# A change to a kernel

A Trainium2 kernel in Tile for eight cores. Each change is traced through the code before it is run; then its result is given, and at the end why.

## The inputs

From the reference program:

~~~python
kernel_name = 'mk_decoder_preln_d1_seqx_r2_ff607e'
~~~

The reference program's inputs, by name, type and shape, before any split over the cores:

~~~text
x: bfloat16 [16, 256, 512]
ctx_1024: bfloat16 [16, 256, 512]
L0_attn_W_in: bfloat16 [2048, 512]
L0_attn_conv_w: bfloat16 [1024, 4]
L0_attn_conv_b: bfloat16 [1024]
L0_attn_W_xproj: bfloat16 [33, 1024]
L0_attn_A_log: bfloat16 [16]
L0_attn_D_param: bfloat16 [1024]
L0_attn_W_out: bfloat16 [512, 1024]
L0_xattn_Wq: bfloat16 [512, 512]
L0_xattn_bq: bfloat16 [512]
L0_xattn_Wk: bfloat16 [512, 512]
L0_xattn_bk: bfloat16 [512]
L0_xattn_Wv: bfloat16 [512, 512]
L0_xattn_bv: bfloat16 [512]
L0_xattn_Wo: bfloat16 [512, 512]
L0_xattn_bo: bfloat16 [512]
L0_ffn_Wr: bfloat16 [512, 8]
L0_ffn_br: bfloat16 [8]
L0_ffn_W1: bfloat16 [8, 512, 2048]
L0_ffn_b1: bfloat16 [8, 2048]
L0_ffn_W2: bfloat16 [8, 2048, 512]
L0_ffn_b2: bfloat16 [8, 512]
~~~

## The kernel

This version passes the check below.

~~~python
import concourse.bass as bass
import concourse.tile as tile
from concourse import mybir
from concourse.libnrt import PhysicalAddress, get_dma_mask_from_physical, logical_to_physical_core_id
from concourse.masks import make_identity
ALL = ("core_a", "core_b", "hbm")
F32 = mybir.dt.float32
BF = mybir.dt.bfloat16
I32 = mybir.dt.int32
U32 = mybir.dt.uint32
OP = mybir.AluOpType
AF = mybir.ActivationFunctionType
X = mybir.AxisListType.X
GROUPS = [list(range(8))]
CAP = 615
def input_shard_spec():
    s = {"x": (ALL, None, None), "ctx_1024": (ALL, None, None)}
    s["L0_ffn_W1"] = (ALL, None, None)
    s["L0_ffn_W2"] = (ALL, None, None)
    s["L0_ffn_b1"] = (ALL, None)
    s["L0_ffn_b2"] = (ALL, None)
    return s
def kernel(tc, ins, outs):
    nc = tc.nc
    V, S, G, T = nc.vector, nc.scalar, nc.gpsimd, nc.tensor
    out = outs[0]
    cnt = [0]
    def evac(o, i):
        cnt[0] += 1
        if cnt[0] % 2:
            V.tensor_copy(out=o, in_=i)
        else:
            S.copy(out=o, in_=i)
    def bc(ap, axis, n):
        a = ap.unsqueeze(axis)
        sh = list(a.shape)
        sh[axis] = n
        return a.broadcast_to(sh)
    main = tc.sbuf_pool(name="main", bufs=1)
    dram = tc.tile_pool(name="dram", bufs=1, space=bass.MemoryType.DRAM)
    with main as mp, dram as dp:
        midp = tc.sbuf_pool(name="mid", bufs=1)
        mid = midp.__enter__()
        ident = mp.tile([128, 128], BF, name="ident")
        make_identity(nc, ident[:])
        ones = mp.tile([1, 512], BF, name="ones")
        G.memset(ones[:], 1.0)
        ones128 = mp.tile([128, 128], BF, name="ones128")
        G.memset(ones128[:], 1.0)
        zer = mid.tile([128, 2048], BF, name="zer")
        G.memset(zer[:], 0.0)
        ustrict = mp.tile([128, 128], BF, name="ustrict")
        G.affine_select(out=ustrict[:], in_=ones128[:], pattern=[[1, 128]], compare_op=OP.is_gt, fill=0.0,
                        base=0, channel_multiplier=-1)
        bmask = mid.tile([128, 8, 32], F32, name="bmask")
        G.memset(bmask[:], 1.0)
        G.affine_select(out=bmask[:], in_=bmask[:], pattern=[[-16, 8], [0, 32]], compare_op=OP.is_ge, fill=0.0,
                        base=0, channel_multiplier=1)
        G.affine_select(out=bmask[:], in_=bmask[:], pattern=[[16, 8], [0, 32]], compare_op=OP.is_ge, fill=0.0,
                        base=15, channel_multiplier=-1)
        sel = mid.tile([128, 8, 32], F32, name="sel")
        G.memset(sel[:], 0.0)
        G.tensor_copy(out=sel[:, :, 15:16], in_=bmask[:, :, 0:1])
        cmask = mid.tile([128, 2, 256], F32, name="cmask")
        G.memset(cmask[:], 1.0)
        G.affine_select(out=cmask[:], in_=cmask[:], pattern=[[-128, 2], [1, 256]], compare_op=OP.is_ge, fill=0.0,
                        base=0, channel_multiplier=-1)
        iota8 = mp.tile([128, 8], F32, name="iota8")
        G.iota(iota8[:], pattern=[[1, 8]], base=0, channel_multiplier=0, allow_small_or_imprecise_dtypes=True)
        iotab = mp.tile([128, 128], BF, name="iotab")
        G.iota(iotab[:], pattern=[[1, 128]], base=1, channel_multiplier=0, allow_small_or_imprecise_dtypes=True)
        iota16 = mp.tile([128, 16], F32, name="iota16")
        G.iota(iota16[:], pattern=[[1, 16]], base=1, channel_multiplier=0, allow_small_or_imprecise_dtypes=True)
        thr6 = mp.tile([128, 6], F32, name="thr6")
        G.iota(thr6[:], pattern=[[128, 6]], base=1, channel_multiplier=0, allow_small_or_imprecise_dtypes=True)
        G.memset(thr6[:, 5:6], float(CAP + 1))
        vals = mp.tile([128, 32, 6], F32, name="vals")
        G.iota(vals[:, :, 0], pattern=[[0, 32]], base=0, channel_multiplier=1, allow_small_or_imprecise_dtypes=True)
        G.iota(vals[:, :, 1].rearrange("p (r j) -> p r j", j=4), pattern=[[1, 8], [0, 4]], base=0,
               channel_multiplier=0, allow_small_or_imprecise_dtypes=True)
        G.iota(vals[:, :, 2].rearrange("p (r j) -> p r j", j=4), pattern=[[0, 8], [1, 4]], base=0,
               channel_multiplier=0, allow_small_or_imprecise_dtypes=True)
        G.memset(vals[:, :, 3], 1.0)
        xs = mid.tile([128, 4, 512], BF, name="xs")
        nc.sync.dma_start(out=xs[:], in_=ins["x"][:, :, :].rearrange("b t d -> (b t) d").rearrange("(p j) d -> p j d", j=4))
        b1 = mp.tile([128, 16], BF, name="b1")
        b2 = mp.tile([1, 512], BF, name="b2")
        bqk = mid.tile([128, 2, 4], BF, name="bqk")
        bvo = mid.tile([1, 2, 512], BF, name="bvo")
        Wr = mp.tile([128, 4, 8], BF, name="Wr")
        br = mp.tile([1, 8], BF, name="br")
        WoutT = mid.tile([128, 8, 512], BF, name="WoutT")
        WqT = mid.tile([128, 4, 512], BF, name="WqT")
        WkT = mid.tile([128, 4, 512], BF, name="WkT")
        WvT = mid.tile([128, 4, 512], BF, name="WvT")
        WoT = mid.tile([128, 4, 512], BF, name="WoT")
        x1 = mid.tile([128, 4, 512], F32, name="x1")
        kT = mid.tile([128, 4, 512], BF, name="kT")
        vaug = mid.tile([128, 4, 16, 33], BF, name="vaug")
        ydr = [dp.tile([4096, 256], BF, name=f"ydr{h}") for h in range(2)]
        xall = dp.tile([4096, 512], BF, name="xall")
        def ln(dst, src_tiles, pool):
            mv = pool.tile([128, 4, 2], F32, name="mv")
            for j in range(4):
                st = pool.tile([128, 6], F32, name="st")
                V.bn_stats(out=st[:], in_=src_tiles(j))
                V.bn_aggr(out=mv[:, j, :], in_=st[:])
            rs = pool.tile([128, 4], F32, name="rs")
            lv = pool.tile([128, 4], F32, name="lv")
            V.tensor_scalar(out=lv[:], in0=mv[:, :, 1], scalar1=1e-5, scalar2=None, op0=OP.add)
            S.activation(out=rs[:], in_=lv[:], func=AF.Ln)
            S.activation(out=rs[:], in_=rs[:], func=AF.Exp, scale=-0.5)
            for j in range(4):
                V.tensor_scalar(out=dst[:, j, :], in0=src_tiles(j), scalar1=mv[:, j, 0:1], scalar2=rs[:, j:j + 1],
                                op0=OP.subtract, op1=OP.mult)
        def act_T(dstT, src, ps, natural):
            for j0 in (0, 2):
                tp = ps.tile([128, 2, 4, 128], BF, name="tp")
                for jj in range(2):
                    for k in range(4):
                        T.transpose(out=tp[:, jj, k, :], in_=src[:, j0 + jj, k * 128:(k + 1) * 128], identity=ident[:])
                if natural:
                    for jj in range(2):
                        evac(dstT[:, :, (j0 + jj) * 128:(j0 + jj + 1) * 128], tp[:, jj])
                else:
                    for jj in range(2):
                        evac(dstT[:].rearrange("d k (p j) -> d k p j", j=4)[:, :, :, j0 + jj], tp[:, jj])
        def w_T(dst, raw, ntiles, nk, ps):
            kk = 8 // ntiles
            for k in range(0, nk, kk):
                tp = ps.tile([128, kk, ntiles, 128], BF, name="tp")
                for q in range(kk):
                    for o in range(ntiles):
                        T.transpose(out=tp[:, q, o, :], in_=raw[:, o, (k + q) * 128:(k + q + 1) * 128], identity=ident[:])
                evac(dst[:, k:k + kk, :], tp[:].rearrange("p k o q -> p k (o q)"))
        with tc.sbuf_pool(name="pa", bufs=1) as pa, tc.sbuf_pool(name="raw", bufs=6) as raw, tc.psum_pool(name="psA", bufs=1) as psA0, \
                tc.psum_pool(name="psT", bufs=2) as psT, tc.psum_pool(name="psM", bufs=4) as psM:
            Winr = []
            for h in range(4):
                Winr.append(raw.tile([128, 4, 512], BF, name="raw"))
                nc.sync.dma_start(out=Winr[h][:],
                                  in_=ins["L0_attn_W_in"][512 * h:512 * h + 512, :].rearrange("(o p) d -> p o d", p=128))
            cw = pa.tile([128, 8, 4], BF, name="cw")
            S.dma_start(out=cw[:], in_=ins["L0_attn_conv_w"][:, :].rearrange("(c p) k -> p c k", p=128))
            cbb = pa.tile([128, 8], BF, name="cbb")
            Db = pa.tile([128, 8], BF, name="Db")
            with nc.allow_non_contiguous_dma(reason="small"):
                S.dma_start(out=cbb[:], in_=ins["L0_attn_conv_b"][:].rearrange("(c p) -> p c", p=128))
                S.dma_start(out=Db[:], in_=ins["L0_attn_D_param"][:].rearrange("(c p) -> p c", p=128))
            alb = pa.tile([128, 1], BF, name="alb")
            with nc.allow_non_contiguous_dma(reason="small"):
                for i in range(8):
                    S.dma_start(out=alb[16 * i:16 * i + 16, :], in_=ins["L0_attn_A_log"][:].rearrange("(s o) -> s o", o=1))
            Wxr = pa.tile([33, 1024], BF, name="Wxr")
            S.dma_start(out=Wxr[:], in_=ins["L0_attn_W_xproj"][:, :])
            ctr = pa.tile([128, 4, 512], BF, name="ctr")
            nc.sync.dma_start(out=ctr[:], in_=ins["ctx_1024"][:, :, :].rearrange("b t d -> (b t) d").rearrange("(i p) d -> p i d", p=128))
            Woutr = []
            for h in range(2):
                Woutr.append(raw.tile([128, 2, 1024], BF, name="raw"))
                nc.sync.dma_start(out=Woutr[h][:], in_=ins["L0_attn_W_out"][256 * h:256 * h + 256, :].rearrange("(o p) d -> p o d", p=128))
            Wqr = []
            for i, n in enumerate(("Wk", "Wv", "Wq", "Wo")):
                Wqr.append(raw.tile([128, 4, 512], BF, name="raw"))
                nc.sync.dma_start(out=Wqr[i][:], in_=ins["L0_xattn_" + n][:, :].rearrange("(o p) d -> p o d", p=128))
            with nc.allow_non_contiguous_dma(reason="small"):
                S.dma_start(out=b1[:], in_=ins["L0_ffn_b1"][0].rearrange("(c p) -> p c", p=128))
                S.dma_start(out=bqk[:, 0, :], in_=ins["L0_xattn_bq"][:].rearrange("(c p) -> p c", p=128))
                S.dma_start(out=bqk[:, 1, :], in_=ins["L0_xattn_bk"][:].rearrange("(c p) -> p c", p=128))
                S.dma_start(out=Wr[:], in_=ins["L0_ffn_Wr"][:, :].rearrange("(k p) e -> p k e", p=128))
            S.dma_start(out=b2[:], in_=ins["L0_ffn_b2"][:, :])
            S.dma_start(out=bvo[:, 0, :], in_=ins["L0_xattn_bv"][:].rearrange("(o d) -> o d", o=1))
            S.dma_start(out=bvo[:, 1, :], in_=ins["L0_xattn_bo"][:].rearrange("(o d) -> o d", o=1))
            S.dma_start(out=br[:], in_=ins["L0_ffn_br"][:].rearrange("(o d) -> o d", o=1))
            for h in range(8):
                nc.sync.dma_start(out=ydr[h % 2][h // 2 * 1024:(h // 2 + 1) * 1024, :].rearrange("(p j) d -> p (j d)", j=8), in_=zer[:])
            xn = pa.tile([128, 4, 512], BF, name="xn")
            ln(xn, lambda j: xs[:, j, :], pa)
            xnT = pa.tile([128, 4, 512], BF, name="xnT")
            act_T(xnT, xn, psT, natural=False)
            WinT = pa.tile([128, 4, 2048], BF, name="WinT")
            for h in range(4):
                w_T(WinT[:, :, 512 * h:512 * h + 512], Winr[h], 4, 4, psT)
            diag = pa.tile([128, 8, 4, 128], BF, name="diag")
            cwf = pa.tile([128, 8, 4], F32, name="cwf")
            G.tensor_copy(out=cwf[:], in_=cw[:])
            for c in range(8):
                for k in range(4):
                    G.tensor_scalar(out=diag[:, c, k, :], in0=ident[:], scalar1=cwf[:, c, k:k + 1], scalar2=None, op0=OP.mult)
            cb = pa.tile([128, 8], F32, name="cb")
            V.tensor_copy(out=cb[:], in_=cbb[:])
            Dp = pa.tile([128, 8], F32, name="Dp")
            V.tensor_copy(out=Dp[:], in_=Db[:])
            Ac = pa.tile([128, 1], F32, name="Ac")
            S.activation(out=Ac[:], in_=alb[:], func=AF.Exp)
            V.tensor_scalar(out=Ac[:], in0=Ac[:], scalar1=-1.0, scalar2=None, op0=OP.mult)
            xp = pa.tile([128, 8, 2, 260], BF, name="xp")
            V.memset(xp[:, :, :, 0:4], 0.0)
            sz = pa.tile([128, 8, 512], BF, name="sz")
            xc = pa.tile([128, 8, 512], BF, name="xc")
            for c in range(8):
                ps = psM.tile([128, 512], F32, name="mm")
                for k in range(4):
                    T.matmul(ps[:], lhsT=WinT[:, k, c * 128:(c + 1) * 128], rhs=xnT[:, k, :], start=k == 0, stop=k == 3)
                V.tensor_copy(out=xp[:, c, :, 4:260], in_=ps[:].rearrange("p (b t) -> p b t", b=2))
                ps2 = psM.tile([128, 512], F32, name="mm")
                for k in range(4):
                    T.matmul(ps2[:].rearrange("p (b t) -> p b t", b=2), lhsT=diag[:, c, k, :], rhs=xp[:, c, :, 1 + k:257 + k],
                             start=k == 0, stop=k == 3)
                S.activation(out=xc[:, c, :], in_=ps2[:], func=AF.Silu, bias=cb[:, c:c + 1])
            for c in range(8):
                ps = psM.tile([128, 512], F32, name="mm")
                for k in range(4):
                    T.matmul(ps[:], lhsT=WinT[:, k, 1024 + c * 128:1024 + (c + 1) * 128], rhs=xnT[:, k, :], start=k == 0, stop=k == 3)
                S.activation(out=sz[:, c, :], in_=ps[:], func=AF.Silu)
            tpx = psT.tile([128, 8, 64], BF, name="tp")
            for c in range(8):
                T.transpose(out=tpx[:, c, 0:33], in_=Wxr[:, c * 128:(c + 1) * 128], identity=ident[0:33, 0:33])
            Wx = pa.tile([128, 8, 3, 128], BF, name="Wx")
            for w in range(2):
                V.tensor_copy(out=Wx[:, :, w, :].rearrange("p c (i s) -> p c i s", i=8), in_=bc(tpx[:, :, 16 * w:16 * w + 16], 2, 8))
            V.tensor_copy(out=Wx[:, :, 2, :], in_=tpx[:, :, 32:33].broadcast_to([128, 8, 128]))
            psd = []
            for w in (2, 0, 1):
                ps = psM.tile([128, 512], F32, name="mm")
                for c in range(8):
                    T.matmul(ps[:], lhsT=Wx[:, c, w, :], rhs=xc[:, c, :], start=c == 0, stop=c == 7)
                psd.append(ps)
            pdt, pB, pC = psd
            dt = pa.tile([128, 512], F32, name="dt")
            V.tensor_scalar(out=dt[:], in0=pdt[:], scalar1=20.0, scalar2=None, op0=OP.min)
            S.activation(out=dt[:], in_=dt[:], func=AF.Exp)
            S.activation(out=dt[:], in_=dt[:], func=AF.Ln, bias=1.0)
            V.tensor_scalar(out=dt[:], in0=dt[:], scalar1=0.001, scalar2=0.1, op0=OP.max, op1=OP.min)
            la = pa.tile([128, 512], F32, name="la")
            V.tensor_scalar(out=la[:], in0=dt[:], scalar1=Ac[:, 0:1], scalar2=-20.0, op0=OP.mult, op1=OP.max)
            zf = pa.tile([128, 256], F32, name="zf")
            G.memset(zf[:], 0.0)
            cum = pa.tile([128, 512], F32, name="cum")
            an = pa.tile([128, 2], F32, name="an")
            tmp = pa.tile([128, 256], F32, name="tmp")
            eL = pa.tile([128, 512], F32, name="eL")
            eR = pa.tile([128, 512], F32, name="eR")
            for b in range(2):
                bs = slice(b * 256, b * 256 + 256)
                V.tensor_tensor_scan(out=cum[:, bs], data0=la[:, bs], data1=zf[:], initial=0.0, op0=OP.add, op1=OP.add)
                V.tensor_tensor(out=tmp[:], in0=cum[:, bs], in1=sel[:].rearrange("p i u -> p (i u)"), op=OP.mult)
                V.tensor_reduce(out=an[:, b:b + 1], in_=tmp[:], axis=X, op=OP.add)
                V.tensor_scalar(out=eL[:, bs], in0=cum[:, bs], scalar1=an[:, b:b + 1], scalar2=40.0, op0=OP.subtract, op1=OP.min)
                V.tensor_scalar(out=eR[:, bs], in0=cum[:, bs], scalar1=an[:, b:b + 1], scalar2=-40.0, op0=OP.subtract, op1=OP.max)
            S.activation(out=eL[:], in_=eL[:], func=AF.Exp)
            S.activation(out=eR[:], in_=eR[:], func=AF.Exp, scale=-1.0)
            Bb = pa.tile([128, 512], F32, name="Bb")
            V.tensor_tensor(out=Bb[:], in0=pB[:], in1=dt[:], op=OP.mult)
            V.tensor_scalar(out=Bb[:], in0=Bb[:], scalar1=-10.0, scalar2=10.0, op0=OP.max, op1=OP.min)
            Rm = pa.tile([128, 512], BF, name="Rm")
            V.tensor_tensor(out=Rm[:], in0=Bb[:], in1=eR[:], op=OP.mult)
            Lm = pa.tile([128, 512], BF, name="Lm")
            for b in range(2):
                bs = slice(b * 256, b * 256 + 256)
                G.tensor_tensor(out=eL[:, bs], in0=eL[:, bs], in1=bmask[:].rearrange("p i u -> p (i u)"), op=OP.mult)
            V.tensor_tensor(out=Lm[:], in0=pC[:], in1=eL[:], op=OP.mult)
            MT = pa.tile([128, 2, 2, 256], BF, name="MT")
            for b in range(2):
                for kt in range(2):
                    ps = psM.tile([128, 512], F32, name="mm")
                    T.matmul(ps[:, 0:256], lhsT=Rm[:, b * 256 + kt * 128:b * 256 + kt * 128 + 128], rhs=Lm[:, b * 256:b * 256 + 256],
                             start=True, stop=True)
                    V.tensor_tensor(out=MT[:, b, kt, :], in0=ps[:, 0:256], in1=cmask[:, kt, :], op=OP.mult)
            xct = pa.tile([128, 4, 1024], BF, name="xct")
            for i in range(4):
                tp = psT.tile([128, 8, 128], BF, name="tp")
                for c in range(8):
                    T.transpose(out=tp[:, c, :], in_=xc[:, c, i * 128:(i + 1) * 128], identity=ident[:])
                evac(xct[:, i, :], tp[:].rearrange("p c q -> p (c q)"))
            for h in range(2):
                w_T(WoutT[:, :, 256 * h:256 * h + 256], Woutr[h], 2, 8, psT)
            y2 = sz
            for c in range(8):
                ps = psM.tile([128, 512], F32, name="mm")
                for b in range(2):
                    T.matmul(ps[:, b * 256:b * 256 + 256], lhsT=xct[:, 2 * b, c * 128:(c + 1) * 128], rhs=MT[:, b, 0, :], start=True, stop=False)
                    T.matmul(ps[:, b * 256 + 128:b * 256 + 256], lhsT=xct[:, 2 * b + 1, c * 128:(c + 1) * 128], rhs=MT[:, b, 1, 128:256], start=False, stop=True)
                V.tensor_tensor(out=sz[:, c, :], in0=ps[:], in1=sz[:, c, :], op=OP.mult)
                V.scalar_tensor_tensor(out=y2[:, c, :], in0=xc[:, c, :], scalar=Dp[:, c:c + 1], in1=sz[:, c, :], op0=OP.mult, op1=OP.add)
            for j in range(4):
                ps = psM.tile([128, 512], F32, name="mm")
                for c in range(8):
                    T.matmul(ps[:], lhsT=y2[:, c, :].rearrange("p (t j) -> p t j", j=4)[:, :, j], rhs=WoutT[:, c, :], start=c == 0, stop=c == 7)
                V.tensor_tensor(out=x1[:, j, :], in0=ps[:], in1=xs[:, j, :], op=OP.add)
            for dst, i in ((WkT, 0), (WvT, 1), (WqT, 2), (WoT, 3)):
                w_T(dst, Wqr[i], 4, 4, psT)
            ctT = pa.tile([128, 4, 512], BF, name="ctT", tag="xn")
            act_T(ctT, ctr, psT, natural=True)
            bkf = pa.tile([128, 4], F32, name="bkf")
            V.tensor_copy(out=bkf[:], in_=bqk[:, 1, :])
            for m in range(4):
                ps = psM.tile([128, 512], F32, name="mm")
                for k in range(4):
                    T.matmul(ps[:], lhsT=WkT[:, k, m * 128:(m + 1) * 128], rhs=ctT[:, k, :], start=k == 0, stop=k == 3)
                S.activation(out=kT[:, m, :], in_=ps[:], func=AF.Identity, bias=bkf[:, m:m + 1])
            G.memset(vaug[:, :, :, 32:33], 1.0)
            for i in range(4):
                ps = psM.tile([128, 512], F32, name="mm")
                for k in range(4):
                    T.matmul(ps[:], lhsT=ctT[:, k, i * 128:(i + 1) * 128], rhs=WvT[:, k, :], start=k == 0, stop=False)
                T.matmul(ps[:], lhsT=ones[:, 0:128], rhs=bvo[:, 0, :], start=False, stop=True)
                V.tensor_copy(out=vaug[:, i, :, 0:32], in_=ps[:].rearrange("p (h d) -> p h d", d=32))
        with tc.sbuf_pool(name="late", bufs=1, side="right") as lp:
            W1 = lp.tile([128, 4, 2048], BF, name="W1")
            W2 = lp.tile([128, 16, 512], BF, name="W2")
            x2 = lp.tile([128, 4, 512], F32, name="x2")
            nc.sync.dma_start(out=W1[:], in_=ins["L0_ffn_W1"][0].rearrange("(k p) h -> p k h", p=128))
            nc.sync.dma_start(out=W2[:], in_=ins["L0_ffn_W2"][0].rearrange("(k p) h -> p k h", p=128))
            with tc.sbuf_pool(name="pb", bufs=1) as pb, tc.sbuf_pool(name="pe", bufs=4) as pe:
                x1n = pb.tile([128, 4, 512], BF, name="x1n")
                ln(x1n, lambda j: x1[:, j, :], pb)
                x1nT = pb.tile([128, 4, 512], BF, name="x1nT")
                qT = pb.tile([128, 4, 512], BF, name="qT")
                bqf = pb.tile([128, 4], F32, name="bqf")
                isq = 1.0 / (32.0 ** 0.5)
                V.tensor_scalar(out=bqf[:], in0=bqk[:, 0, :], scalar1=isq, scalar2=None, op0=OP.mult)
                cc = pb.tile([128, 4, 512], BF, name="cc")
                ccT = pb.tile([128, 4, 512], BF, name="ccT")
                with tc.psum_pool(name="psT2", bufs=2) as psT, tc.psum_pool(name="psM2", bufs=2) as psM:
                    act_T(x1nT, x1n, psT, natural=False)
                    for m in range(4):
                        ps = psM.tile([128, 512], F32, name="mm")
                        for k in range(4):
                            T.matmul(ps[:], lhsT=WqT[:, k, m * 128:(m + 1) * 128], rhs=x1nT[:, k, :], start=k == 0, stop=k == 3)
                        S.activation(out=qT[:, m, :], in_=ps[:], func=AF.Identity, bias=bqf[:, m:m + 1], scale=isq)
                with tc.psum_pool(name="psS", bufs=2) as psS, tc.psum_pool(name="psO", bufs=1) as psO:
                    for b in range(2):
                        for half in range(2):
                            po = [psO.tile([128, 8, 64], F32, name=f"po{qt}_{half}") for qt in range(2)]
                            for hg in (2 * half, 2 * half + 1):
                                for rp in range(2):
                                    sc = psS.tile([128, 2, 512], F32, name="sc")
                                    for kt in range(2):
                                        for ri in range(2):
                                            r = rp * 2 + ri
                                            T.matmul(sc[:, ri, kt * 256:kt * 256 + 256],
                                                     lhsT=kT[32 * r:32 * r + 32, hg, b * 256 + kt * 128:b * 256 + kt * 128 + 128],
                                                     rhs=qT[32 * r:32 * r + 32, hg, b * 256:b * 256 + 256], start=True, stop=True)
                                    ex = pe.tile([128, 2, 512], BF, name="ex")
                                    S.activation(out=ex[:], in_=sc[:], func=AF.Exp)
                                    for ri in range(2):
                                        h = hg * 4 + rp * 2 + ri
                                        for qt in range(2):
                                            for kt in range(2):
                                                T.matmul(po[qt][:, h % 8, 0:33], lhsT=ex[:, ri, kt * 256 + qt * 128:kt * 256 + qt * 128 + 128],
                                                         rhs=vaug[:, 2 * b + kt, h, :], start=kt == 0, stop=kt == 1)
                            for qt in range(2):
                                rec = pe.tile([128, 8], F32, name="rec")
                                V.reciprocal(out=rec[:], in_=po[qt][:, :, 32])
                                V.tensor_tensor(out=cc[:, 2 * b + qt, half * 256:half * 256 + 256].rearrange("p (h d) -> p h d", d=32),
                                                in0=po[qt][:, :, 0:32], in1=bc(rec[:], 2, 32), op=OP.mult)
                with tc.psum_pool(name="psT3", bufs=2) as psT, tc.psum_pool(name="psM3", bufs=4) as psM:
                    act_T(ccT, cc, psT, natural=True)
                    for j in range(4):
                        ps = psM.tile([128, 512], F32, name="mm")
                        for m in range(4):
                            T.matmul(ps[:], lhsT=ccT[:, m, :].rearrange("p (t j) -> p t j", j=4)[:, :, j], rhs=WoT[:, m, :], start=m == 0, stop=False)
                        T.matmul(ps[:], lhsT=ones[:, 0:128], rhs=bvo[:, 1, :], start=False, stop=True)
                        V.tensor_tensor(out=x2[:, j, :], in0=ps[:], in1=x1[:, j, :], op=OP.add)
            midp.__exit__(None, None, None)
            with tc.sbuf_pool(name="pc", bufs=1) as pc:
                x3 = pc.tile([128, 4, 512], BF, name="x3")
                gx = pc.tile([128, 8, 4], F32, name="gx")
                gm = pc.tile([128, 8, 4], F32, name="gm")
                with tc.psum_pool(name="psT4", bufs=2) as psT, tc.psum_pool(name="psM4", bufs=1) as psM:
                    ln(x3, lambda j: x2[:, j, :], pc)
                    x3T = pc.tile([128, 4, 512], BF, name="x3T")
                    act_T(x3T, x3, psT, natural=True)
                    pl = psM.tile([128, 4, 8], F32, name="pl")
                    for j in range(4):
                        for k in range(4):
                            T.matmul(pl[:, j, :], lhsT=x3T[:, k, j * 128:(j + 1) * 128], rhs=Wr[:, k, :], start=k == 0, stop=False)
                        T.matmul(pl[:, j, :], lhsT=ones[:, 0:128], rhs=br[:], start=False, stop=True)
                    lg = pc.tile([128, 4, 8], F32, name="lg")
                    V.tensor_copy(out=lg[:], in_=pl[:])
                    mx = pc.tile([128, 4, 8], F32, name="mx")
                    mi = pc.tile([128, 4, 8], U32, name="mi")
                    for j in range(4):
                        V.max(out=mx[:, j, :], in_=lg[:, j, :])
                        V.max_index(out=mi[:, j, :], in_max=mx[:, j, :], in_values=lg[:, j, :])
                    lm = pc.tile([128, 4, 8], F32, name="lm")
                    V.tensor_tensor(out=lm[:], in0=mx[:], in1=mx[:, :, 0:1].broadcast_to([128, 4, 8]), op=OP.subtract)
                    S.activation(out=lm[:], in_=lm[:], func=AF.Exp)
                    sm = pc.tile([128, 4], F32, name="sm")
                    V.tensor_reduce(out=sm[:], in_=lm[:], axis=X, op=OP.add)
                    V.reciprocal(out=sm[:], in_=sm[:])
                    g2 = pc.tile([128, 4, 2], F32, name="g2")
                    V.tensor_tensor(out=g2[:], in0=lm[:, :, 0:2], in1=bc(sm[:], 2, 2), op=OP.mult)
                    mif = pc.tile([128, 4, 2], F32, name="mif")
                    V.tensor_copy(out=mif[:], in_=mi[:, :, 0:2])
                    ge2 = pc.tile([128, 2, 8, 4], F32, name="ge2")
                    for k in range(2):
                        V.tensor_tensor(out=ge2[:, k], in0=bc(iota8[:], 2, 4), in1=bc(mif[:, :, k], 1, 8), op=OP.is_equal)
                        V.tensor_tensor(out=ge2[:, k], in0=ge2[:, k], in1=bc(g2[:, :, k], 1, 8), op=OP.mult)
                    V.tensor_tensor(out=gx[:], in0=ge2[:, 0], in1=ge2[:, 1], op=OP.add)
                with tc.collective(replica_groups=GROUPS, shared_outs=[gm[:], xall[:]], sems=2) as cl:
                    sg, sx = cl.sems
                    n1 = cl.remote_dma_broadcast_einops(gm[:], gx[:], remote_sem=sg, rearrange="R P S F -> S P R F")
                    n2 = cl.remote_dma_broadcast_einops(xall[:, :].rearrange("(q j) d -> q (j d)", j=4), x3[:].rearrange("p j d -> p (j d)"),
                                                        remote_sem=sx, repeat="R p c -> S (R p) c")
                    cl.wait_inc(sg, n1, acquire=[gm[:]])
                    cl.wait_inc(sx, n2, acquire=[xall[:]])
                psC = tc.psum_pool(name="psC", bufs=1)
                with psC as psC:
                    g = gm[:].rearrange("p r j -> p (r j)")
                    lo = pc.tile([128, 1], F32, name="lo")
                    V.memset(lo[:], 0.0)
                    for it in range(4):
                        step = 16.0 ** -(it + 1)
                        th = pc.tile([128, 16], F32, name=f"th{it}")
                        V.tensor_scalar(out=th[:], in0=iota16[:], scalar1=step, scalar2=lo[:, 0:1], op0=OP.mult, op1=OP.add)
                        cmp = pc.tile([128, 16, 32], BF, name=f"cmp{it}")
                        V.tensor_tensor(out=cmp[:], in0=bc(g, 1, 16), in1=bc(th[:], 2, 32), op=OP.is_ge)
                        pk = psC.tile([128, 16, 32], F32, name="pk")
                        T.matmul(pk[:].rearrange("p a b -> p (a b)"), lhsT=ones128[:], rhs=cmp[:].rearrange("p a b -> p (a b)"), start=True, stop=True)
                        ct = pc.tile([128, 16], F32, name=f"ct{it}")
                        V.tensor_reduce(out=ct[:], in_=pk[:], axis=X, op=OP.add)
                        V.scalar_tensor_tensor(out=ct[:], in0=ct[:], scalar=CAP - 0.5, in1=th[:], op0=OP.is_ge, op1=OP.mult)
                        mt = pc.tile([128, 1], F32, name=f"mt{it}")
                        V.tensor_reduce(out=mt[:], in_=ct[:], axis=X, op=OP.max)
                        lo2 = pc.tile([128, 1], F32, name=f"lo{it}")
                        V.tensor_tensor(out=lo2[:], in0=mt[:], in1=lo[:], op=OP.max)
                        lo = lo2
                    hi = pc.tile([128, 1], F32, name="hi")
                    V.tensor_scalar(out=hi[:], in0=lo[:], scalar1=16.0 ** -4, scalar2=None, op0=OP.add)
                    V.tensor_scalar(out=lo[:], in0=lo[:], scalar1=1e-30, scalar2=None, op0=OP.max)
                    cls = pc.tile([128, 2, 32], F32, name="cls")
                    V.tensor_scalar(out=cls[:, 0, :], in0=g, scalar1=hi[:, 0:1], scalar2=None, op0=OP.is_ge)
                    V.scalar_tensor_tensor(out=cls[:, 1, :], in0=g, scalar=lo[:, 0:1], in1=cls[:, 0, :], op0=OP.is_ge, op1=OP.subtract)
                    rsum = pc.tile([128, 16], BF, name="rsum")
                    with nc.allow_low_precision(reason="counts up to 4"):
                        V.tensor_reduce(out=rsum[:], in_=cls[:].rearrange("p a (r j) -> p (a r) j", j=4), axis=X, op=OP.add)
                    pp = psC.tile([128, 2, 16], F32, name="pp")
                    T.matmul(pp[:, 0, :], lhsT=ustrict[:], rhs=rsum[:], start=True, stop=True)
                    T.matmul(pp[:, 1, :], lhsT=ones128[:], rhs=rsum[:], start=True, stop=True)
                    xsn = pc.tile([128, 64], F32, name="xsn")
                    zc = pc.tile([128, 64], F32, name="zc")
                    V.memset(zc[:], 0.0)
                    cf = cls[:].rearrange("p a c -> p (a c)")
                    V.tensor_tensor_scan(out=xsn[:], data0=cf, data1=zc[:], initial=0.0, op0=OP.add, op1=OP.add)
                    V.tensor_tensor(out=xsn[:], in0=xsn[:], in1=cf, op=OP.subtract)
                    tot = pc.tile([128, 16], F32, name="tot")
                    V.tensor_copy(out=tot[:], in_=pp[:, 1, :])
                    sct = pc.tile([128, 16], F32, name="sct")
                    V.tensor_tensor_scan(out=sct[:], data0=tot[:], data1=zc[:, 0:16], initial=0.0, op0=OP.add, op1=OP.add)
                    V.tensor_tensor(out=sct[:], in0=sct[:], in1=tot[:], op=OP.subtract)
                    V.tensor_tensor(out=sct[:], in0=sct[:], in1=pp[:, 0, :], op=OP.add)
                    x4 = xsn[:].rearrange("p (a j) -> p a j", j=4)
                    V.tensor_tensor(out=sct[:], in0=sct[:], in1=x4[:, :, 0], op=OP.subtract)
                    V.tensor_tensor(out=x4, in0=x4, in1=bc(sct[:], 2, 4), op=OP.add)
                    V.scalar_tensor_tensor(out=xsn[:], in0=xsn[:], scalar=1.0, in1=cf, op0=OP.add, op1=OP.mult)
                    sl = pc.tile([128, 32], F32, name="sl")
                    V.tensor_tensor(out=sl[:], in0=xsn[:, 0:32], in1=xsn[:, 32:64], op=OP.add)
                    ge = pc.tile([128, 32, 6], F32, name="ge")
                    V.tensor_tensor(out=ge[:], in0=bc(sl[:], 2, 6), in1=bc(thr6[:], 1, 32), op=OP.is_ge)
                    asum = pc.tile([128, 32], F32, name="asum")
                    V.tensor_reduce(out=asum[:], in_=ge[:, :, 1:5], axis=X, op=OP.add)
                    bb = pc.tile([128, 32], BF, name="bb")
                    V.scalar_tensor_tensor(out=bb[:], in0=asum[:], scalar=-128.0, in1=sl[:], op0=OP.mult, op1=OP.add)
                    oa = pc.tile([128, 32, 5], F32, name="oa")
                    V.tensor_tensor(out=oa[:], in0=ge[:, :, 0:5], in1=ge[:, :, 1:6], op=OP.subtract)
                    ghb = pc.tile([128, 32], BF, name="ghb")
                    V.tensor_copy(out=ghb[:], in_=g)
                    V.tensor_copy(out=vals[:, :, 4], in_=ghb[:])
                    V.tensor_tensor(out=vals[:, :, 5], in0=g, in1=ghb[:], op=OP.subtract)
                    rv = pc.tile([128, 32, 5, 6], BF, name="rv")
                    V.tensor_tensor(out=rv[:], in0=bc(oa[:], 3, 6), in1=bc(vals[:], 2, 5), op=OP.mult)
                    ohb = pc.tile([128, 32, 128], BF, name="ohb")
                    pi = psC.tile([128, 5, 6], F32, name="pi")
                    for q in range(4):
                        V.tensor_tensor(out=ohb[:, 8 * q:8 * q + 8, :], in0=bc(iotab[:], 1, 8), in1=bc(bb[:, 8 * q:8 * q + 8], 2, 128), op=OP.is_equal)
                        for c in range(8 * q, 8 * q + 8):
                            T.matmul(pi[:].rearrange("p a b -> p (a b)"), lhsT=ohb[:, c, :], rhs=rv[:, c].rearrange("p a b -> p (a b)"),
                                     start=c == 0, stop=c == 31)
                    pis = pc.tile([128, 5, 6], F32, name="pis")
                    V.tensor_copy(out=pis[:], in_=pi[:])
                    gate = pc.tile([128, 5], F32, name="gate")
                    V.tensor_tensor(out=gate[:], in0=pis[:, :, 4], in1=pis[:, :, 5], op=OP.add)
                    ixf = pc.tile([128, 5], F32, name="ixf")
                    V.scalar_tensor_tensor(out=ixf[:], in0=pis[:, :, 0], scalar=4.0, in1=pis[:, :, 2], op0=OP.mult, op1=OP.add)
                    V.scalar_tensor_tensor(out=ixf[:], in0=pis[:, :, 1], scalar=512.0, in1=ixf[:], op0=OP.mult, op1=OP.add)
                    V.scalar_tensor_tensor(out=ixf[:], in0=pis[:, :, 3], scalar=-8192.0, in1=ixf[:], op0=OP.mult, op1=OP.add)
                    idx = pc.tile([128, 5], I32, name="idx")
                    V.tensor_scalar(out=idx[:], in0=ixf[:], scalar1=8192.0, scalar2=None, op0=OP.add)
                with tc.psum_pool(name="psT5", bufs=2) as psT, tc.psum_pool(name="psM5", bufs=4) as psM, tc.sbuf_pool(name="pd", bufs=1) as pd:
                    xg = pd.tile([128, 5, 512], BF, name="xg")
                    G.memset(xg[:], 0.0)
                    for a in range(5):
                        G.indirect_dma_start(out=xg[:, a, :], out_offset=None, in_=xall[:, :],
                                             in_offset=bass.IndirectOffsetOnAxis(ap=idx[:, a:a + 1].bitcast(U32), axis=0),
                                             bounds_check=4095, oob_is_err=False)
                    xgT = pd.tile([128, 4, 640], BF, name="xgT")
                    for a in range(5):
                        tp = psT.tile([128, 4, 128], BF, name="tp")
                        for k in range(4):
                            T.transpose(out=tp[:, k, :], in_=xg[:, a, k * 128:(k + 1) * 128], identity=ident[:])
                        evac(xgT[:, :, a * 128:(a + 1) * 128], tp[:])
                    b1f = pd.tile([128, 16], F32, name="b1f")
                    V.tensor_copy(out=b1f[:], in_=b1[:])
                    hT = pd.tile([128, 16, 640], BF, name="hT")
                    for (n0, n1_) in ((0, 512), (512, 640)):
                        for m in range(16):
                            ps = psM.tile([128, 512], F32, name="mm")
                            for k in range(4):
                                T.matmul(ps[:, 0:n1_ - n0], lhsT=W1[:, k, m * 128:(m + 1) * 128], rhs=xgT[:, k, n0:n1_], start=k == 0, stop=k == 3)
                            S.activation(out=hT[:, m, n0:n1_], in_=ps[:, 0:n1_ - n0], func=AF.Silu, bias=b1f[:, m:m + 1])
                    og = [pd.tile([128, 5, 256], BF, name=f"og{h}") for h in range(2)]
                    rx = [pd.tile([128, 8, 1024], BF, name=f"rx{h}") for h in range(2)]
                    fin = [pd.tile([128, 4, 256], BF, name=f"fin{h}") for h in range(2)]
                    fa = [pd.tile([128, 7, 1024], BF, name=f"fa{h}") for h in range(2)]
                    of = out[:, :, :].rearrange("b t d -> (b t) d").rearrange("(r p j) d -> p r j d", r=8, p=128)
                    def w2_half(h):
                        cs = slice(256 * h, 256 * h + 256)
                        for a in range(5):
                            ps = psM.tile([128, 256], F32, name="mm")
                            for m in range(16):
                                T.matmul(ps[:], lhsT=hT[:, m, a * 128:(a + 1) * 128], rhs=W2[:, m, cs], start=m == 0, stop=False)
                            T.matmul(ps[:], lhsT=ones[:, 0:128], rhs=b2[:, cs], start=False, stop=True)
                            V.tensor_scalar(out=og[h][:, a, :], in0=ps[:], scalar1=gate[:, a:a + 1], scalar2=None, op0=OP.mult)
                            G.indirect_dma_start(out=ydr[h][:, :], out_offset=bass.IndirectOffsetOnAxis(ap=idx[:, a:a + 1].bitcast(U32), axis=0),
                                                 in_=og[h][:, a, :], in_offset=None, bounds_check=4095, oob_is_err=False)
                    def exch(cl, h):
                        return cl.remote_dma_broadcast_einops(rx[h][:], ydr[h][:, :].rearrange("(q j) d -> q (j d)", j=4),
                                                              remote_sem=cl.sems[h], rearrange="R (S p) c -> S p R c")
                    def to_rank0(cl, h):
                        for arm in tc.SwitchCoreId([mybir.EngineType.Pool, mybir.EngineType.SP, mybir.EngineType.Activation], n=128):
                            rank = arm.logical % 8
                            if rank:
                                src = arm.pa.phys
                                dst = PhysicalAddress.from_phys(logical_to_physical_core_id(arm.logical - rank, 0, trn_type="TRN2"))
                                cl.remote_dma(fa[h][:, rank - 1, :], fin[h][:].rearrange("p j d -> p (j d)"), remote_sem=cl.sems[2 + h], pid=dst.pnc,
                                              routing_id=dst.rid, dma_engine_mask=get_dma_mask_from_physical(src, dst.phys))
                            else:
                                inc = 0
                                for r in range(1, 8):
                                    o = logical_to_physical_core_id(arm.logical + r, 0, trn_type="TRN2")
                                    inc += bin(get_dma_mask_from_physical(o, arm.pa.phys)).count("1")
                                cl.wait_inc(cl.sems[2 + h], inc, acquire=[fa[h][:]])
                                cs = slice(256 * h, 256 * h + 256)
                                nc.sync.dma_start(out=of[:, 0, :, cs], in_=fin[h][:])
                                fv = fa[h][:].rearrange("p r (j d) -> p r j d", j=4)
                                for r in range(1, 8):
                                    (nc.sync if r % 2 else S).dma_start(out=of[:, r, :, cs], in_=fv[:, r - 1])
                    with tc.collective(replica_groups=GROUPS, shared_outs=[rx[0][:], rx[1][:], fa[0][:], fa[1][:]], sems=4) as cl:
                        w2_half(0)
                        na = exch(cl, 0)
                        cl.wait_inc(cl.sems[0], na, acquire=[rx[0][:]])
                        w2_half(1)
                        nb = exch(cl, 1)
                        cl.wait_inc(cl.sems[1], nb, acquire=[rx[1][:]])
                        V.tensor_tensor(out=rx[0][:, 0:4, :], in0=rx[0][:, 0:4, :], in1=rx[0][:, 4:8, :], op=OP.add)
                        V.tensor_tensor(out=rx[0][:, 0:2, :], in0=rx[0][:, 0:2, :], in1=rx[0][:, 2:4, :], op=OP.add)
                        V.tensor_tensor(out=rx[0][:, 0, :], in0=rx[0][:, 0, :], in1=rx[0][:, 1, :], op=OP.add)
                        V.tensor_tensor(out=fin[0][:], in0=rx[0][:, 0, :].rearrange("p (j d) -> p j d", j=4), in1=x2[:, :, 0:256], op=OP.add)
                        to_rank0(cl, 0)
                        for q in range(2):
                            ps = psM.tile([128, 2, 256], F32, name="mm")
                            for r in range(8):
                                T.matmul(ps[:].rearrange("p j d -> p (j d)"), lhsT=ident[:], rhs=rx[1][:, r, q * 512:q * 512 + 512], start=r == 0, stop=r == 7)
                            V.tensor_tensor(out=fin[1][:, 2 * q:2 * q + 2, :], in0=ps[:], in1=x2[:, 2 * q:2 * q + 2, 256:512], op=OP.add)
                        to_rank0(cl, 1)
~~~

## The check

Each version is built for the chip and then run in the instruction-level simulator with its race detector on. The run must end, and the outputs must be finite and agree with the reference within bounds. A version can fail by a data race, a semaphore race, a deadlock, NaN or inf, wrong values, a read of memory that it has not written, or a refusal by the build. The simulator fills memory that was never written with NaN and refuses most reads of bytes that still belong to an earlier tile. Tile gives a tile its slot at its first write; tiles of one tag take their slots in the order in which the code first writes them, while other ready work may be reordered; a deadlock over slots is found when the kernel is built.

## Change 1, to the kernel above

~~~diff
--- before.py
+++ after.py
@@ -517,14 +517,18 @@
                     of = out[:, :, :].rearrange("b t d -> (b t) d").rearrange("(r p j) d -> p r j d", r=8, p=128)
                     def w2_half(h):
                         cs = slice(256 * h, 256 * h + 256)
+                        earlier = []
                         for a in range(5):
                             ps = psM.tile([128, 256], F32, name="mm")
                             for m in range(16):
                                 T.matmul(ps[:], lhsT=hT[:, m, a * 128:(a + 1) * 128], rhs=W2[:, m, cs], start=m == 0, stop=False)
                             T.matmul(ps[:], lhsT=ones[:, 0:128], rhs=b2[:, cs], start=False, stop=True)
                             V.tensor_scalar(out=og[h][:, a, :], in0=ps[:], scalar1=gate[:, a:a + 1], scalar2=None, op0=OP.mult)
-                            G.indirect_dma_start(out=ydr[h][:, :], out_offset=bass.IndirectOffsetOnAxis(ap=idx[:, a:a + 1].bitcast(U32), axis=0),
+                            w = G.indirect_dma_start(out=ydr[h][:, :], out_offset=bass.IndirectOffsetOnAxis(ap=idx[:, a:a + 1].bitcast(U32), axis=0),
                                                  in_=og[h][:, a, :], in_offset=None, bounds_check=4095, oob_is_err=False)
+                            for e in earlier:
+                                tc.declare_no_dep(w.ins, e.ins, reason="each token has one slot of an expert: the rows differ")
+                            earlier.append(w)
                     def exch(cl, h):
                         return cl.remote_dma_broadcast_einops(rx[h][:], ydr[h][:, :].rearrange("(q j) d -> q (j d)", j=4),
                                                               remote_sem=cl.sems[h], rearrange="R (S p) c -> S p R c")
@@ -535,7 +539,7 @@
                                 src = arm.pa.phys
                                 dst = PhysicalAddress.from_phys(logical_to_physical_core_id(arm.logical - rank, 0, trn_type="TRN2"))
                                 cl.remote_dma(fa[h][:, rank - 1, :], fin[h][:].rearrange("p j d -> p (j d)"), remote_sem=cl.sems[2 + h], pid=dst.pnc,
-                                              routing_id=dst.rid, dma_engine_mask=get_dma_mask_from_physical(src, dst.phys))
+                                              routing_id=dst.rid, dma_engine_mask=get_dma_mask_from_physical(src, dst.phys), local_sem=cl.sems[4 + h])
                             else:
                                 inc = 0
                                 for r in range(1, 8):
@@ -547,21 +551,23 @@
                                 fv = fa[h][:].rearrange("p r (j d) -> p r j d", j=4)
                                 for r in range(1, 8):
                                     (nc.sync if r % 2 else S).dma_start(out=of[:, r, :, cs], in_=fv[:, r - 1])
-                    with tc.collective(replica_groups=GROUPS, shared_outs=[rx[0][:], rx[1][:], fa[0][:], fa[1][:]], sems=4) as cl:
+                    with tc.collective(replica_groups=GROUPS, shared_outs=[rx[0][:], rx[1][:], fa[0][:], fa[1][:]], sems=6) as cl:
                         w2_half(0)
                         na = exch(cl, 0)
                         cl.wait_inc(cl.sems[0], na, acquire=[rx[0][:]])
                         w2_half(1)
                         nb = exch(cl, 1)
                         cl.wait_inc(cl.sems[1], nb, acquire=[rx[1][:]])
-                        V.tensor_tensor(out=rx[0][:, 0:4, :], in0=rx[0][:, 0:4, :], in1=rx[0][:, 4:8, :], op=OP.add)
-                        V.tensor_tensor(out=rx[0][:, 0:2, :], in0=rx[0][:, 0:2, :], in1=rx[0][:, 2:4, :], op=OP.add)
-                        V.tensor_tensor(out=rx[0][:, 0, :], in0=rx[0][:, 0, :], in1=rx[0][:, 1, :], op=OP.add)
-                        V.tensor_tensor(out=fin[0][:], in0=rx[0][:, 0, :].rearrange("p (j d) -> p j d", j=4), in1=x2[:, :, 0:256], op=OP.add)
+                        def tree(r, dst, x):
+                            V.tensor_tensor(out=r[:, 0:4, :], in0=r[:, 0:4, :], in1=r[:, 4:8, :], op=OP.add)
+                            V.tensor_tensor(out=r[:, 0:2, :], in0=r[:, 0:2, :], in1=r[:, 2:4, :], op=OP.add)
+                            V.tensor_tensor(out=r[:, 0, :], in0=r[:, 0, :], in1=r[:, 1, :], op=OP.add)
+                            V.tensor_tensor(out=dst, in0=r[:, 0, :].rearrange("p (j d) -> p j d", d=256), in1=x, op=OP.add)
+                        tree(rx[0][:], fin[0][:], x2[:, :, 0:256])
                         to_rank0(cl, 0)
-                        for q in range(2):
-                            ps = psM.tile([128, 2, 256], F32, name="mm")
-                            for r in range(8):
-                                T.matmul(ps[:].rearrange("p j d -> p (j d)"), lhsT=ident[:], rhs=rx[1][:, r, q * 512:q * 512 + 512], start=r == 0, stop=r == 7)
-                            V.tensor_tensor(out=fin[1][:, 2 * q:2 * q + 2, :], in0=ps[:], in1=x2[:, 2 * q:2 * q + 2, 256:512], op=OP.add)
+                        ps = psM.tile([128, 2, 256], F32, name="mm")
+                        for r in range(8):
+                            T.matmul(ps[:].rearrange("p j d -> p (j d)"), lhsT=ident[:], rhs=rx[1][:, r, 512:1024], start=r == 0, stop=r == 7)
+                        tree(rx[1][:, :, 0:512], fin[1][:, 0:2, :], x2[:, 0:2, 256:512])
+                        V.tensor_tensor(out=fin[1][:, 2:4, :], in0=ps[:], in1=x2[:, 2:4, 256:512], op=OP.add)
                         to_rank0(cl, 1)
~~~

### Trace

1. Hunks in order.
 - `w2_half`: the five scatters into `ydr[h]` get pairwise `tc.declare_no_dep`. This touches DRAM `ydr0`/`ydr1`, `idx` and `og[h]`.
 - `to_rank0`: the send gains `local_sem=cl.sems[4 + h]`.
 - The collective goes from `sems=4` to `sems=6`.
 - The adds over `rx[0]` move into `tree(r, dst, x)`.
 - Half 1: the `q` loop becomes one matmul group over columns 512:1024, a `tree` over columns 0:512 of `rx[1]`, and one add from PSUM. This touches `rx[1]`, `fin[1]`, `x2` and tag `mm`.

2. `w2_half` loop by hand. At a=0 `earlier` is empty, so the first scatter keeps every dependency. At a=1 one pair is freed. At a=2 two are freed, and at a=4 four, which makes 10 pairs per half. The list is created inside the function, so half 0 and half 1 do not mix. They also write different tensors, `ydr[0]` and `ydr[1]`.

3. Can two scatters in flight write one row? The Trainium skill (DMA: Bandwidth & Descriptors) says that two DMAs through one engine are not ordered in their writes, so the rows themselves must differ.
 - `sl` gives each kept token a running number from 1. The first class is counted before the second, and `cls[:, 1, :]` subtracts `cls[:, 0, :]`, so no token is counted twice.
 - `oa` picks the block: slot 1 gives a=0, slot 128 gives a=0, slot 129 gives a=1 (`thr6` = 1, 129, 257, 385, 513, 616), and slot 615 gives a=4.
 - `bb` = sl − 128·asum: 128 stays 128, 129 becomes 1, 615 becomes 103. Slot 616 has `ge[5]`=1, so `oa[4]`=0 and it is dropped.
 - Each (p, a) therefore receives at most one token, and each token one (p, a). The row is 512·r + 4·p + j, at most 3584+508+3 = 4095, and unique.

4. What do empty slots write? There `pis` is 0, so `ixf`=0 and `idx`=8192, which exceeds `bounds_check=4095` with `oob_is_err=False`. No shared dummy row is written. A filled slot has −8192 and +8192 cancelling exactly in fp32. The scatters are disjoint byte by byte.

5. Are the zero fill and the scatters still ordered? The fills come from `nc.sync.dma_start(out=ydr[h % 2]...)`. The freed pairs name scatters only, so the edges to the fills are not declared away. Scatter a=0 has to wait for them, and the later ones follow it on the same issuing queue. A wait made before a=0 is issued also precedes the issue of a=1..4.

6. Does `exch` still wait for all five scatters? It reads `ydr[h][:, :]` whole. Before, the chain a=0→…→a=4 made waiting on a=4 enough; now that chain is gone. The declarations name `w.ins, e.ins` and never the exchange, so the read-after-write edges are not removed by them. Whether the tracker keeps five concurrent writers, or lets the last whole-tensor writer replace the others, is not printed. This is the largest residual doubt, for a data race.

7. Does dropping the chain expose `og[h]` or `idx`? `og[h][:, a, :]` is a separate slice per a, written by VectorE before its scatter, and that edge remains. `idx` is only read.

8. `local_sem`. Indices: h=0 gives sems 2 and 4, h=1 gives 3 and 5. With `sems=6` the valid indices are 0..5, so none is out of range and none is shared. Sems 0 and 1 serve the exchanges. Rank 0's wait on `cl.sems[2 + h]` keeps its count `inc`, summed over seven senders, because the remote increments are unaltered.

9. Who waits on sems 4 and 5? No printed line does. A wait met by wrong increments is impossible where there is no wait. What remains is the clearing of those semaphores when the collective ends, with a send perhaps still in flight. How the collective closes its semaphores is left out, as is what the send used for local completion before. `fin[0]` is not written after its send, nor is `fin[1]`, so no buffer reuse needs that local completion on the printed lines. No fault follows from them.

10. `tree` on half 0: `r` is `rx[0][:]`, [128,8,1024]. The adds go 4+4, 2+2, 1+1, then `r[:, 0, :]` as (j d) with d=256 gives j=4, matching `fin[0][:]` and `x2[:, :, 0:256]`. These are the same four operations as before.

11. Half 1 shapes. `rx[1][:, :, 0:512]` is [128,8,512]. Its last view is [128,2,256], matching `fin[1][:, 0:2, :]` and `x2[:, 0:2, 256:512]`. The matmuls read columns 512:1024 for r=0..7, start at r=0 and stop at r=7, with N=512 fp32 = 2048 bytes, one bank. `ps` [128,2,256] goes with `fin[1][:, 2:4, :]` and `x2[:, 2:4, 256:512]`. Tokens j=0,1 and j=2,3 are each covered once.

12. Does the in-place tree spoil the matmul input? The tree writes columns 0:512 of slots 0..3, while the matmuls read columns 512:1024. The bytes are disjoint, and even a conservative tracker would only order them. Both follow `cl.wait_inc(cl.sems[1], nb, acquire=[rx[1][:]])`, so peer writes have landed.

13. Legality and accuracy. The adds in `tree` take SBUF inputs, all starting at partition 0. The final add has one PSUM input and an fp32 SBUF one, as the skill's PSUM page permits (at most one PSUM tensor). bf16 rounding across three add levels equals that already used for half 0. Each token has at most a few nonzero expert contributions, so most adds are with zero.

14. PSUM slots: tag `mm` has 4 buffers, `tp` 2, so 6 of 8 banks, with one tile fewer than before. Evacuation by VectorE frees the tile. Names: the `r` and `x` parameters are local to `tree`, and its body uses neither outer value.

15. Weighing. Values, shapes, slots and row disjointness all close. Two unseen points remain: whether `exch` keeps all five writers (data race), and what closes unwaited sems 4 and 5 (semaphore race). The riskiest new access is the concurrent scatter into `ydr[h]`, closed by the unique slot numbers and `idx` = 8192 for empty slots. A pass is the likelier result.

Verdict before the run: it passes the check (chance of passing: 66 in 100).

### Result

The version failed with a semaphore race.

~~~text
concourse.bass_interp.WorkerRaceCondition: Worker process crashed during simulation: 2 (exit code 1), 3 (exit code 1), 4 (exit code 1), 5 (exit code 1), 6 (exit code 1), 7 (exit code 1), 8 (exit code 1)
Worker 2 raised bass_rust.SemaphoreRace: Pool (I-6984) clears semaphore 107:collective_6_88 from 16 to 0 but is not ordered after these increments of it, which may then land after it:
Pool (I-2177) (incremented it to 16)
(The other workers' errors are in this exception's `raised`, and on stderr.)
~~~

## Why change 1 failed

Another version passed the same check. Against the failing version:

~~~diff
--- before.py
+++ after.py
@@ -540,6 +540,10 @@
                                 dst = PhysicalAddress.from_phys(logical_to_physical_core_id(arm.logical - rank, 0, trn_type="TRN2"))
                                 cl.remote_dma(fa[h][:, rank - 1, :], fin[h][:].rearrange("p j d -> p (j d)"), remote_sem=cl.sems[2 + h], pid=dst.pnc,
                                               routing_id=dst.rid, dma_engine_mask=get_dma_mask_from_physical(src, dst.phys), local_sem=cl.sems[4 + h])
+                                if h:
+                                    n = bin(get_dma_mask_from_physical(src, dst.phys)).count("1")
+                                    for q in range(2):
+                                        cl.wait_inc(cl.sems[4 + q], n, acquire_for_writing=[fin[q][:]], block_collective=True)
                             else:
                                 inc = 0
                                 for r in range(1, 8):
~~~

The change adds `local_sem=cl.sems[4 + h]` to each send in `to_rank0` and raises `sems=4` to `sems=6`, but no printed line announces a count on `cl.sems[4]` or `cl.sems[5]`. When a send has finished reading `fin[h]`, it raises that semaphore. The message shows one such semaphore, `107:collective_6_88`, at 16, and a Pool clear to 0 that is not ordered after the increment by `Pool (I-2177)`. It is one of the two new local semaphores, since the version that passed differs only by waits on those two in the sender arm; besides, workers 2 to 8 crashed and worker 1 is not named, which fits the arms with nonzero `rank`, the only ones that send.

The rule, from the message: a clear must be ordered after every earlier increment of that semaphore. Announced counts are waited for at the latest at the kernel's end; these were never announced.

The repair calls `cl.wait_inc(cl.sems[4 + q], n, acquire_for_writing=[fin[q][:]], block_collective=True)` for both halves in the sender arm when `h` is 1. With `block_collective=True` this is a Pool wait, so the Pool clear comes after both counts. It cures the missing order rather than silencing the check.

The code shows no harm to `fin`, which is not rewritten after its sends; but by the message the increments may land after the clear.

The trace in hindsight. Step 9 went wrong. It found the fault's place, "No printed line does", and named "the clearing of those semaphores when the collective ends, with a send perhaps still in flight", then concluded "No fault follows from them". It assumed that an unwaited semaphore matters only if a buffer is reused. The code shows otherwise by comparison: `cl.sems[0]`, `[1]`, `[2]` and `[3]` each have a `cl.wait_inc`, while the new `local_sem=cl.sems[4 + h]` makes increments that have none. Its sentence "A wait met by wrong increments is impossible" covers only half of a semaphore race; a clear not ordered after an increment is another form, and it is the one in the message. Step 15 listed it again but let it weigh less than the scatters.

Step 5 leans on one issuing queue for scatters a=1..4; that holds only if the scheduler keeps their order, which it did not check. Neither this nor step 6's doubt, whether `exch` waits for all five scatters, is the fault: the passing version keeps the declarations unchanged.

To carry over. When a change gives a remote DMA a new `local_sem`, look for a `wait_inc` of its full count that precedes the semaphore's clear, even if the source buffer is never rewritten.
